# A change to a kernel

A Trainium2 kernel in raw Bass for eight cores. Each change is traced through the code before it is run; then its result is given, and at the end why.

## The inputs

From the reference program:

~~~python
kernel_name = 'mk_dlrm_tower_d1_rec_r8_fe93c4'
~~~

The reference program's inputs, by name, type and shape, before any split over the cores:

~~~text
dense_ctx: float32 [2048, 16]
ids: int32 [2048, 27]
tbl_0: float32 [1000, 128]
tbl_1: float32 [1250, 128]
tbl_2: float32 [1000, 128]
tbl_3: float32 [1000, 128]
tbl_4: float32 [12500, 128]
tbl_5: float32 [1250, 128]
tbl_6: float32 [1000, 128]
tbl_7: float32 [1000, 128]
tbl_8: float32 [12500, 128]
tbl_9: float32 [125000, 128]
tbl_10: float32 [12500, 128]
tbl_11: float32 [1000, 128]
tbl_12: float32 [1000, 128]
tbl_13: float32 [12500, 128]
tbl_14: float32 [12500, 128]
tbl_15: float32 [12500, 128]
tbl_16: float32 [1250, 128]
tbl_17: float32 [12500, 128]
tbl_18: float32 [1000, 128]
tbl_19: float32 [12500, 128]
tbl_20: float32 [1000, 128]
tbl_21: float32 [1000, 128]
tbl_22: float32 [1000, 128]
tbl_23: float32 [1000, 128]
tbl_24: float32 [12500, 128]
tbl_25: float32 [1000, 128]
tbl_26: float32 [1000, 128]
W_top1: float32 [367, 512]
b_top1: float32 [512]
W_top2: float32 [512, 256]
b_top2: float32 [256]
W_top3: float32 [256, 1]
~~~

## The kernel

This version passes the check below.

~~~python
from contextlib import ExitStack
import numpy as np
import concourse.bass as bass
from concourse import mybir
F32 = mybir.dt.float32
F32R = mybir.dt.float32r
I32 = mybir.dt.int32
ALU = mybir.AluOpType
ACT = mybir.ActivationFunctionType
P = 128
CORES = 8
BATCH = 2048
B = BATCH // CORES
HALVES = B // P
F = 27
D = 128
CTX = 16
H1, H2 = 512, 256
PAIRS = F * (F - 1) // 2
ROWS = 1000
CHUNKS = -(-ROWS // P)
ONE_HOT = (0, 2, 3, 6, 11, 12, 20, 21, 22, 23, 25, 26)
UNIT = 2
HOT_UNITS = len(ONE_HOT) // UNIT
RAW_SLOTS = 4
SPLIT_SLOTS = 4
HOT_SLOTS = 3
ACT_CHUNKS = (0, 2, 2, 1, 2, 2)
GATHERED = tuple(f for f in range(F) if f not in ONE_HOT)
SIZES = (4, 4, 4, 3)
assert sum(SIZES) == len(GATHERED)
ROW_ORDER = [(h, k) for h in range(HALVES) for k in range(len(SIZES))]
ROW_UNITS = [GATHERED[sum(SIZES[:k]):sum(SIZES[:k + 1])] for k in range(len(SIZES))]
COLUMNS = ONE_HOT + GATHERED
PACE = ((0, 0, 0, 0), (0, 0, 0, 0), (0, 1, 1, 1), (2, 2, 2),
        (3, 4, 4, 4), (5, 6, 6, 6), (7, 8, 8, 8), (9, 10, 10))
FS = 32
J = 4
DUPS = FS - F
COPIES = ((0, 32, 10, 0, 4), (1, 32, 14, 0, 4), (2, 32, 18, 0, 4), (3, F, 22, 0, 4))
OVER = ((2, 21, 5, 3, 1), (3, 21, 6, 0, 4), (0, 10, 21, 0, 4), (1, DUPS, 1, 0, 4), (2, 10, 25, 0, 2))
CTX_Q = 3
CTX_ROWS = slice(32 * CTX_Q + F, 32 * CTX_Q + FS)
CTX_J = J
CTX_PAD = DUPS * CTX_J - CTX
STRIP = P // 4
GROUPS = 8
BANKS = 8
X_BANKS = (0, 1)
GRAM_BANKS = (range(4, 8), range(0, 4))
L1_BANKS = (4, 5, 4, 5)
L2_BANKS = ((6, 7), (0, 1))
Y_BANK = 2
assert GROUPS * len(GRAM_BANKS[0]) == STRIP
ACT_SAMPLES = (0, 1)
DVE_SAMPLES = (2, 3)
T1 = H1 // P
T2 = H2 // P
W3_AT = T1 * H2
B1_AT = W3_AT + T2
B2_AT = B1_AT + T1
REST = B2_AT + T2
WHOLE_UNITS = 1
WHOLE = WHOLE_UNITS * UNIT
assert WHOLE <= RAW_SLOTS
FILLS = (("hot", 0), ("hot", 1), ("row", 0, 0), ("hot", 2), ("row", 0, 1), ("row", 0, 2), ("hot", 3),
         ("row", 0, 3), ("hot", 4), ("row", 1, 0), ("hot", 5), ("row", 1, 1), ("row", 1, 2), ("row", 1, 3))
def fills_of(h):
    return 1 + max(i for i, s in enumerate(FILLS) if s[0] == "hot" or s[1] <= h)
def build(nc, ids, hot_ids, ctx_t, tables, hot_tables, w1z, rest, out):
    ctx = ExitStack()
    with ctx:
        def sb(name, shape, dt=F32):
            return ctx.enter_context(nc.sbuf_tensor(name, shape, dt))
        def psum(name, shape):
            return ctx.enter_context(nc.psum_tensor(name, shape, F32))
        def sem(name):
            return ctx.enter_context(nc.semaphore(name))
        ident = sb("ident", [P, P])
        row_of = sb("row_of", [P, CHUNKS])
        minus_row = sb("minus_row", [P, CHUNKS])
        ids_sb = sb("ids_sb", [P, HALVES, F], I32)
        hot_ids_sb = sb("hot_ids_sb", [P, HOT_UNITS, UNIT * B], I32)
        raw = sb("raw", [P, RAW_SLOTS, CHUNKS * D])
        tab_hi = sb("tab_hi", [P, SPLIT_SLOTS, CHUNKS * D], F32R)
        tab_lo = sb("tab_lo", [P, SPLIT_SLOTS, CHUNKS * D], F32R)
        one_hot = sb("one_hot", [P, HOT_SLOTS, CHUNKS, UNIT * B], F32R)
        rows = sb("rows", [P, HALVES, len(GATHERED), D])
        x = sb("x", [P, B, FS])
        z = sb("z", [P, J, B])
        w1 = sb("w1", [P, J, H1])
        rest_sb = sb("rest_sb", [P, REST])
        h1 = sb("h1", [P, T1, B])
        h2 = sb("h2", [P, T2, B])
        y = sb("y", [1, B])
        banks = psum("banks", [P, BANKS, 512])
        y_ps = banks[0:1, Y_BANK, 0:B]
        def w2(k, c):
            return rest_sb[:, k * H2 + c * P:k * H2 + (c + 1) * P]
        def w3(c):
            return rest_sb[:, W3_AT + c:W3_AT + c + 1]
        def b1(t):
            return rest_sb[:, B1_AT + t:B1_AT + t + 1]
        def b2(c):
            return rest_sb[:, B2_AT + c:B2_AT + c + 1]
        ids_loaded = sem("ids_loaded")
        hot_ids_loaded = [sem(f"hot_ids_loaded{u}") for u in range(HOT_UNITS)]
        raw_loaded = [sem(f"raw_loaded{i}") for i in range(RAW_SLOTS)]
        w1_loaded = sem("w1_loaded")
        rest_loaded = sem("rest_loaded")
        ctx_loaded = sem("ctx_loaded")
        gathered = [[sem(f"gathered{h}_{k}") for k in range(len(SIZES))] for h in range(HALVES)]
        stored = sem("stored")
        ident_zero = sem("ident_zero")
        ident_done = sem("ident_done")
        row_done = sem("row_done")
        x_dups_done = sem("x_dups_done")
        oh_ready = sem("oh_ready")
        oh_act_ready = sem("oh_act_ready")
        distance_done = sem("distance_done")
        minus_row_done = sem("minus_row_done")
        hot_done = sem("hot_done")
        tab_hi_done = sem("tab_hi_done")
        tab_lo_done = sem("tab_lo_done")
        transposed = sem("transposed")
        x_out = sem("x_out")
        gram_ready = sem("gram_ready")
        z_under_act = sem("z_under_act")
        z_under_dve = sem("z_under_dve")
        z_act = sem("z_act")
        z_dve = sem("z_dve")
        l1_ready = sem("l1_ready")
        relu1_act = sem("relu1_act")
        relu1_dve = sem("relu1_dve")
        l2_ready = sem("l2_ready")
        relu2_act = sem("relu2_act")
        relu2_dve = sem("relu2_dve")
        y_ready = sem("y_ready")
        y_done = sem("y_done")
        def half(h):
            return slice(h * P, (h + 1) * P)
        def copy_pairs(engine, copy, h, samples, under, signal):
            src = banks[:, GRAM_BANKS[h][0]:GRAM_BANKS[h][-1] + 1, 0:GROUPS * 2 * F].rearrange(
                "p a (g e m) -> p e m a g", e=2, m=F)
            dst = z[:, :, half(h)].rearrange("p j (s a g) -> p s j a g", s=4, g=GROUPS)
            def place(s, rect):
                q, rows, column, j, n = rect
                return copy(dst[32 * q:32 * q + rows, s, j:j + n],
                            src[32 * s:32 * s + rows, s % 2, column:column + n])
            engine.wait_ge(gram_ready, h + 1)
            for s in samples:
                for rect in COPIES:
                    last = place(s, rect)
                last.then_inc(under, 1)
            for n, s in enumerate(samples):
                engine.wait_ge(under, len(samples) * h + n + 1)
                for rect in OVER:
                    last = place(s, rect)
            last.then_inc(signal, 1)
        block = ctx.enter_context(nc.Block())
        @block.sync
        def _(sp):
            def load_hot_ids(u):
                sp.dma_start(hot_ids_sb[:, u, :],
                             hot_ids[u:u + 1, :].to_broadcast([P, UNIT * B])).then_inc(hot_ids_loaded[u], 16)
            def load_table(i):
                before = i - RAW_SLOTS
                if 0 <= before < WHOLE:
                    sp.wait_ge(hot_done, before + 1)
                elif before >= 0:
                    sp.wait_ge(tab_lo_done, before - WHOLE + 1)
                sp.dma_start(raw[:, i % RAW_SLOTS, :], hot_tables[i, :, :]).then_inc(raw_loaded[i % RAW_SLOTS], 16)
            sp.dma_start(ids_sb[:, :, :], ids.rearrange("(h p) f -> p h f", p=P)).then_inc(ids_loaded, 16)
            load_hot_ids(0)
            for i in range(RAW_SLOTS):
                load_table(i)
                load_hot_ids(i + 1)
            load_hot_ids(5)
            sp.dma_start(z[CTX_ROWS, 0:CTX_J, :], ctx_t.rearrange("(r j) b -> r j b", j=CTX_J)).then_inc(ctx_loaded, 16)
            for i in range(RAW_SLOTS, len(ONE_HOT)):
                load_table(i)
            sp.dma_start(w1[:, :, :], w1z).then_inc(w1_loaded, 16)
            sp.dma_start(rest_sb[:, :], rest).then_inc(rest_loaded, 16)
            sp.wait_ge(y_done, 1)
            sp.dma_start(out.rearrange("b o -> o b"), y[:, :]).then_inc(stored, 16)
            sp.wait_ge(stored, 16)
        @block.gpsimd
        def _(pool):
            pool.memset(ident[:, :], 0.0).then_inc(ident_zero, 1)
            pool.wait_ge(ident_zero, 1)
            pool.affine_select(out=ident[:, :], in_=ident[:, :], compare_op=ALU.not_equal, fill=1.0,
                               base=0, pattern=[[-1, P]], channel_multiplier=1).then_inc(ident_done, 1)
            pool.iota(row_of[:, :], pattern=[[1, CHUNKS]], base=0, channel_multiplier=CHUNKS,
                      allow_small_or_imprecise_dtypes=True).then_inc(row_done, 1)
            pool.wait_ge(ids_loaded, 16)
            for portion, (h, k) in enumerate(ROW_ORDER):
                for f, tables_first in zip(ROW_UNITS[k], PACE[portion]):
                    if tables_first:
                        pool.wait_ge(hot_done, tables_first)
                    pool.indirect_dma_start(
                        out=rows[:, h, GATHERED.index(f), :], out_offset=None, in_=tables[f][:, :],
                        in_offset=bass.IndirectOffsetOnAxis(ap=ids_sb[:, h, f:f + 1], axis=0),
                    ).then_inc(gathered[h][k], 16)
        @block.vector
        def _(dve):
            def compare(u, chunks):
                dve.wait_ge(hot_ids_loaded[u], 16)
                if u >= HOT_SLOTS:
                    dve.wait_ge(hot_done, UNIT * (u - HOT_SLOTS + 1))
                for c in chunks:
                    dve.tensor_scalar(one_hot[:, u % HOT_SLOTS, c, :], hot_ids_sb[:, u, :],
                                      row_of[:, c:c + 1], None, ALU.is_equal).then_inc(oh_ready, 1)
            def split_table(i):
                dve.wait_ge(tab_hi_done, i - WHOLE + 1)
                slot = (i - WHOLE) % SPLIT_SLOTS
                dve.tensor_tensor(tab_lo[:, slot, :], raw[:, i % RAW_SLOTS, :], tab_hi[:, slot, :].bitcast(F32),
                                  ALU.subtract).then_inc(tab_lo_done, 1)
            def copy_dups():
                dve.wait_ge(x_out, FILLS.index(("hot", (DUPS - 1) // UNIT)) + 1)
                dve.tensor_copy(x[:, :, F:FS], x[:, :, 0:DUPS]).then_inc(x_dups_done, 1)
            def copy_z(h):
                copy_pairs(dve, dve.tensor_copy, h, DVE_SAMPLES, z_under_dve, z_dve)
            def relu1(h, t):
                if (h, t) == (0, 1):
                    dve.wait_ge(rest_loaded, 16)
                dve.wait_ge(l1_ready, T1 * h + t + 1)
                dve.tensor_scalar(h1[:, t, half(h)], banks[:, L1_BANKS[t], 0:P], b1(t), 0.0,
                                  ALU.add, ALU.max).then_inc(relu1_dve, 1)
            def relu2(h):
                dve.wait_ge(l2_ready, h + 1)
                dve.tensor_scalar(h2[:, 1, half(h)], banks[:, L2_BANKS[h][1], 0:P], b2(1), 0.0,
                                  ALU.add, ALU.max).then_inc(relu2_dve, 1)
            dve.wait_ge(row_done, 1)
            compare(0, range(8))
            compare(1, range(6))
            compare(2, range(6))
            split_table(2)
            split_table(3)
            compare(3, range(5))
            split_table(4)
            compare(3, range(5, 7))
            split_table(5)
            split_table(6)
            split_table(7)
            compare(4, range(6))
            split_table(8)
            split_table(9)
            compare(5, range(6))
            split_table(10)
            split_table(11)
            copy_dups()
            copy_z(0)
            copy_z(1)
            relu1(0, 1)
            relu1(0, 3)
            relu2(0)
            relu1(1, 1)
            relu1(1, 3)
            relu2(1)
            dve.wait_ge(y_ready, HALVES)
            dve.tensor_copy(y[:, :].rearrange("o (h i s) -> o h s i", h=HALVES, s=4),
                            y_ps.rearrange("o (h s i) -> o h s i", h=HALVES, s=4)).then_inc(y_done, 1)
        @block.scalar
        def _(act):
            act.wait_ge(row_done, 1)
            act.activation(minus_row[:, :], row_of[:, :], ACT.Copy, scale=-1.0).then_inc(minus_row_done, 1)
            def compare(u):
                act.wait_ge(minus_row_done, 1)
                act.wait_ge(hot_ids_loaded[u], 16)
                if u >= HOT_SLOTS:
                    act.wait_ge(hot_done, UNIT * (u - HOT_SLOTS + 1))
                chunks = range(CHUNKS - ACT_CHUNKS[u], CHUNKS)
                for c in chunks:
                    act.activation(one_hot[:, u % HOT_SLOTS, c, :], hot_ids_sb[:, u, :], ACT.Abs,
                                   bias=minus_row[:, c:c + 1]).then_inc(distance_done, 1)
                for n, c in enumerate(chunks):
                    act.wait_ge(distance_done, sum(ACT_CHUNKS[:u]) + n + 1)
                    at = one_hot[:, u % HOT_SLOTS, c, :]
                    act.activation(at, at.bitcast(F32), ACT.Relu, bias=1.0, scale=-1.0).then_inc(oh_act_ready, 1)
            def split_table(i):
                act.wait_ge(raw_loaded[i % RAW_SLOTS], 16 * (i // RAW_SLOTS + 1))
                if i - WHOLE >= SPLIT_SLOTS:
                    act.wait_ge(hot_done, i - SPLIT_SLOTS + 1)
                act.copy(tab_hi[:, (i - WHOLE) % SPLIT_SLOTS, :], raw[:, i % RAW_SLOTS, :]).then_inc(tab_hi_done, 1)
            def copy_x(unit, s0, ns, at):
                c = COLUMNS.index(unit[0])
                act.copy(x[:, s0:s0 + ns, c:c + len(unit)],
                         banks[:, X_BANKS[at % len(X_BANKS)], 0:len(unit) * ns].rearrange("p (f b) -> p b f", b=ns)
                         ).then_inc(x_out, 1)
            def copy_hot(u):
                act.wait_ge(hot_done, UNIT * (u + 1))
                copy_x(ONE_HOT[UNIT * u:UNIT * u + UNIT], 0, B, FILLS.index(("hot", u)))
            def copy_rows(h, k):
                act.wait_ge(transposed, ROW_ORDER.index((h, k)) + 1)
                copy_x(ROW_UNITS[k], h * P, P, FILLS.index(("row", h, k)))
            def copy_z(h):
                copy_pairs(act, act.copy, h, ACT_SAMPLES, z_under_act, z_act)
            def relu1(h, t):
                if (h, t) == (0, 0):
                    act.wait_ge(rest_loaded, 16)
                act.wait_ge(l1_ready, T1 * h + t + 1)
                act.activation(h1[:, t, half(h)], banks[:, L1_BANKS[t], 0:P], ACT.Relu,
                               bias=b1(t)).then_inc(relu1_act, 1)
            def relu2(h):
                act.wait_ge(l2_ready, h + 1)
                act.activation(h2[:, 0, half(h)], banks[:, L2_BANKS[h][0], 0:P], ACT.Relu,
                               bias=b2(0)).then_inc(relu2_act, 1)
            compare(1)
            compare(2)
            split_table(2)
            split_table(3)
            copy_hot(0)
            compare(3)
            split_table(4)
            split_table(5)
            copy_hot(1)
            split_table(6)
            copy_rows(0, 0)
            split_table(7)
            copy_hot(2)
            copy_rows(0, 1)
            split_table(8)
            copy_rows(0, 2)
            split_table(9)
            compare(4)
            copy_hot(3)
            copy_rows(0, 3)
            split_table(10)
            split_table(11)
            compare(5)
            copy_hot(4)
            copy_rows(1, 0)
            copy_hot(5)
            copy_rows(1, 1)
            copy_rows(1, 2)
            copy_rows(1, 3)
            copy_z(0)
            copy_z(1)
            relu1(0, 0)
            relu1(0, 2)
            relu2(0)
            relu1(1, 0)
            relu1(1, 2)
            relu2(1)
        @block.tensor
        def _(pe):
            def bank_free(fill):
                at = FILLS.index(fill)
                if at >= len(X_BANKS):
                    pe.wait_ge(x_out, at - len(X_BANKS) + 1)
                return banks[:, X_BANKS[at % len(X_BANKS)], :]
            def hot_unit(u):
                dst = bank_free(("hot", u))
                whole = u < WHOLE_UNITS
                for i in range(UNIT):
                    table = UNIT * u + i
                    slot = (table - WHOLE) % SPLIT_SLOTS
                    if whole:
                        pe.wait_ge(raw_loaded[table], 16)
                        parts = [raw[:, table, :]]
                    else:
                        pe.wait_ge(tab_lo_done, table - WHOLE + 1)
                        parts = [tab_hi[:, slot, :], tab_lo[:, slot, :]]
                    for c in range(CHUNKS):
                        if i == 0:
                            own = CHUNKS - ACT_CHUNKS[u]
                            if c < own:
                                pe.wait_ge(oh_ready, CHUNKS * u - sum(ACT_CHUNKS[:u]) + c + 1)
                            else:
                                pe.wait_ge(oh_act_ready, sum(ACT_CHUNKS[:u]) + c - own + 1)
                        hot = one_hot[:, u % HOT_SLOTS, c, i * B:(i + 1) * B]
                        if whole:
                            hot = hot.bitcast(F32)
                        for n, part in enumerate(parts):
                            last = pe.matmul(dst[:, i * B:(i + 1) * B], part[:, c * D:(c + 1) * D], hot,
                                             start=(c == n == 0), stop=(c == CHUNKS - 1 and n == len(parts) - 1))
                    last.then_inc(hot_done, 1)
            def row_unit(h, k):
                dst = bank_free(("row", h, k))
                if (h, k) == (0, 0):
                    pe.wait_ge(ident_done, 1)
                pe.wait_ge(gathered[h][k], 16 * len(ROW_UNITS[k]))
                for i, f in enumerate(ROW_UNITS[k]):
                    last = pe.transpose(dst[:, i * P:(i + 1) * P], rows[:, h, GATHERED.index(f), :], ident[:, :])
                last.then_inc(transposed, 1)
            def gram(h):
                pe.wait_ge(x_out, fills_of(h))
                if h == 0:
                    pe.wait_ge(x_dups_done, 1)
                for i in range(STRIP):
                    bank, at = GRAM_BANKS[h][i // GROUPS], i % GROUPS * 2 * F
                    for s in (0, 2):
                        s0 = h * P + 4 * i + s
                        last = pe.matmul(banks[32 * s:32 * s + 2 * FS, bank, at:at + 2 * F],
                                         x[:, s0:s0 + 2, :].rearrange("p b f -> p (b f)"), x[:, s0:s0 + 2, 0:F],
                                         start=True, stop=True)
                last.then_inc(gram_ready, 1)
            def wait_relu1(h, t):
                pe.wait_ge(relu1_dve if t % 2 else relu1_act, T1 // 2 * h + t // 2 + 1)
            def layer1(h, t):
                if (h, t) == (0, 0):
                    pe.wait_ge(w1_loaded, 16)
                    pe.wait_ge(ctx_loaded, 16)
                if t == 0:
                    pe.wait_ge(z_act, h + 1)
                    pe.wait_ge(z_dve, h + 1)
                if L1_BANKS[t] in L1_BANKS[:t]:
                    wait_relu1(h, t - 2)
                dst = banks[:, L1_BANKS[t], 0:P]
                for j in range(J):
                    last = pe.matmul(dst, w1[:, j, t * P:(t + 1) * P], z[:, j, half(h)],
                                     start=(j == 0), stop=(j == J - 1))
                last.then_inc(l1_ready, 1)
            def layer2(h, t):
                if (h, t) == (0, 0):
                    pe.wait_ge(rest_loaded, 16)
                wait_relu1(h, t)
                for c in range(T2):
                    last = pe.matmul(banks[:, L2_BANKS[h][c], 0:P], w2(t, c), h1[:, t, half(h)],
                                     start=(t == 0), stop=(t == T1 - 1))
                if t == T1 - 1:
                    last.then_inc(l2_ready, 1)
            def layer3(h):
                for c, done in enumerate((relu2_act, relu2_dve)):
                    pe.wait_ge(done, h + 1)
                    last = pe.matmul(y_ps[:, half(h)], w3(c), h2[:, c, half(h)], start=(c == 0), stop=(c == T2 - 1))
                last.then_inc(y_ready, 1)
            hot_unit(0)
            hot_unit(1)
            row_unit(0, 0)
            hot_unit(2)
            row_unit(0, 1)
            row_unit(0, 2)
            hot_unit(3)
            row_unit(0, 3)
            hot_unit(4)
            row_unit(1, 0)
            hot_unit(5)
            row_unit(1, 1)
            row_unit(1, 2)
            row_unit(1, 3)
            gram(0)
            gram(1)
            layer1(0, 0)
            layer1(0, 1)
            layer2(0, 0)
            layer1(0, 2)
            layer2(0, 1)
            layer1(0, 3)
            layer2(0, 2)
            layer2(0, 3)
            layer1(1, 0)
            layer1(1, 1)
            layer3(0)
            layer2(1, 0)
            layer1(1, 2)
            layer2(1, 1)
            layer1(1, 3)
            layer2(1, 2)
            layer2(1, 3)
            layer3(1)
def w1_rows():
    column = np.full((4, FS, J), -1)
    for q, rows, first, j, n in COPIES + OVER:
        column[q, :rows, j:j + n] = range(first, first + n)
    unused = PAIRS + CTX
    at = np.full((4, FS, J), unused)
    met = set()
    for cell in np.ndindex(*column.shape):
        a, b = sorted((COLUMNS[cell[1] % F], COLUMNS[column[cell]]))
        if column[cell] >= 0 and a != b and (a, b) not in met:
            met.add((a, b))
            at[cell] = a * F - a * (a + 1) // 2 + b - a - 1
    at[CTX_Q, F:FS, 0:CTX_J] = (PAIRS + np.arange(CTX + CTX_PAD).clip(max=CTX)).reshape(-1, CTX_J)
    assert sorted(at[at != unused]) == [*range(unused)]
    return at.reshape(P, J)
def by_strip(a):
    return a.reshape(len(a), -1, STRIP, 4).swapaxes(2, 3).reshape(len(a), -1)
def by_partition(a):
    return a.reshape(-1, P, a.shape[-1]).transpose(1, 0, 2).reshape(P, -1)
def kernel(**inputs):
    import concourse.bacc as bacc
    from concourse.bass_utils import run_bass_kernel_spmd as run
    nc = bacc.Bacc("TRN2", target_bir_lowering=False, num_devices=CORES)
    arrays = [{} for _ in range(CORES)]
    def given(name, of_core):
        for core in range(CORES):
            arrays[core]["in_" + name] = of_core[core]
        a = of_core[0]
        return nc.dram_tensor("in_" + name, a.shape, mybir.dt.from_np(a.dtype), kind="ExternalInput").ap()
    def repeated(name, a):
        return given(name, [np.ascontiguousarray(a)] * CORES)
    def split(name, a, axis, shape):
        return given(name, [np.ascontiguousarray(part).reshape(shape) for part in np.split(a, CORES, axis)])
    ids = np.asarray(inputs["ids"])
    w1 = np.asarray(inputs["W_top1"])
    padded = np.concatenate([w1, np.zeros((1, H1), w1.dtype)])
    rest = np.concatenate([by_partition(np.asarray(a).reshape(-1, n)) for a, n in (
        (inputs["W_top2"], H2), (inputs["W_top3"], 1), (inputs["b_top1"], 1), (inputs["b_top2"], 1))], 1)
    hot = [np.asarray(inputs[f"tbl_{f}"]) for f in ONE_HOT]
    pad = np.zeros((P * CHUNKS - ROWS, D), hot[0].dtype)
    hot_tables = np.stack([np.concatenate([t, pad]).reshape(P, CHUNKS * D) for t in hot])
    args = [split("ids", ids, 0, (B, F)),
            split("hot_ids", ids.T[list(ONE_HOT)], 1, (HOT_UNITS, UNIT * B)),
            split("ctx_t", by_strip(np.pad(np.asarray(inputs["dense_ctx"]).T, ((0, CTX_PAD), (0, 0)))), 1,
                  (CTX + CTX_PAD, B)),
            {f: repeated(f"tbl_{f}", inputs[f"tbl_{f}"]) for f in GATHERED},
            repeated("hot_tables", hot_tables), repeated("w1z", padded[w1_rows()]), repeated("rest", rest)]
    out = nc.dram_tensor("out_0", (B, 1), F32, kind="ExternalOutput").ap()
    build(nc, *args, out)
    r = run(nc, arrays, core_ids=list(range(CORES)))
    return np.concatenate([r.results[core]["out_0"] for core in range(CORES)])
~~~

## The check

Each version is built for the chip and then run in the instruction-level simulator with its race detector on. The run must end, and the outputs must be finite and agree with the reference within bounds. A version can fail by a data race, a semaphore race, a deadlock, NaN or inf, wrong values, a read of memory that it has not written, or a refusal by the build. The simulator fills memory that was never written with NaN and refuses most reads of bytes that still belong to an earlier tile.

## Change 1, to the kernel above

~~~diff
--- before.py
+++ after.py
@@ -48,9 +48,9 @@
 BANKS = 8
 X_BANKS = (0, 1)
 GRAM_BANKS = (range(4, 8), range(0, 4))
-L1_BANKS = (4, 5, 4, 5)
-L2_BANKS = ((6, 7), (0, 1))
-Y_BANK = 2
+L1_BANKS = GRAM_BANKS
+L2_BANKS = ((4, 5), (6, 7))
+Y_BANKS = (0, 1)
 assert GROUPS * len(GRAM_BANKS[0]) == STRIP
 ACT_SAMPLES = (0, 1)
 DVE_SAMPLES = (2, 3)
@@ -94,7 +94,8 @@
         h2 = sb("h2", [P, T2, B])
         y = sb("y", [1, B])
         banks = psum("banks", [P, BANKS, 512])
-        y_ps = banks[0:1, Y_BANK, 0:B]
+        def y_ps(h):
+            return banks[0:1, Y_BANKS[h], 0:P]
         def w2(k, c):
             return rest_sb[:, k * H2 + c * P:k * H2 + (c + 1) * P]
         def w3(c):
@@ -181,7 +182,7 @@
                 load_table(i)
             sp.dma_start(w1[:, :, :], w1z).then_inc(w1_loaded, 16)
             sp.dma_start(rest_sb[:, :], rest).then_inc(rest_loaded, 16)
-            sp.wait_ge(y_done, 1)
+            sp.wait_ge(y_done, HALVES)
             sp.dma_start(out.rearrange("b o -> o b"), y[:, :]).then_inc(stored, 16)
             sp.wait_ge(stored, 16)
         @block.gpsimd
@@ -224,8 +225,12 @@
                 if (h, t) == (0, 1):
                     dve.wait_ge(rest_loaded, 16)
                 dve.wait_ge(l1_ready, T1 * h + t + 1)
-                dve.tensor_scalar(h1[:, t, half(h)], banks[:, L1_BANKS[t], 0:P], b1(t), 0.0,
+                dve.tensor_scalar(h1[:, t, half(h)], banks[:, L1_BANKS[h][t], 0:P], b1(t), 0.0,
                                   ALU.add, ALU.max).then_inc(relu1_dve, 1)
+            def copy_y(h):
+                dve.wait_ge(y_ready, h + 1)
+                dve.tensor_copy(y[:, half(h)].rearrange("o (i s) -> o i s", s=4),
+                                y_ps(h).rearrange("o (s i) -> o i s", s=4)).then_inc(y_done, 1)
             def relu2(h):
                 dve.wait_ge(l2_ready, h + 1)
                 dve.tensor_scalar(h2[:, 1, half(h)], banks[:, L2_BANKS[h][1], 0:P], b2(1), 0.0,
@@ -253,13 +258,12 @@
             copy_z(1)
             relu1(0, 1)
             relu1(0, 3)
-            relu2(0)
             relu1(1, 1)
             relu1(1, 3)
+            relu2(0)
             relu2(1)
-            dve.wait_ge(y_ready, HALVES)
-            dve.tensor_copy(y[:, :].rearrange("o (h i s) -> o h s i", h=HALVES, s=4),
-                            y_ps.rearrange("o (h s i) -> o h s i", h=HALVES, s=4)).then_inc(y_done, 1)
+            copy_y(0)
+            copy_y(1)
         @block.scalar
         def _(act):
             act.wait_ge(row_done, 1)
@@ -299,7 +303,7 @@
                 if (h, t) == (0, 0):
                     act.wait_ge(rest_loaded, 16)
                 act.wait_ge(l1_ready, T1 * h + t + 1)
-                act.activation(h1[:, t, half(h)], banks[:, L1_BANKS[t], 0:P], ACT.Relu,
+                act.activation(h1[:, t, half(h)], banks[:, L1_BANKS[h][t], 0:P], ACT.Relu,
                                bias=b1(t)).then_inc(relu1_act, 1)
             def relu2(h):
                 act.wait_ge(l2_ready, h + 1)
@@ -338,9 +342,9 @@
             copy_z(1)
             relu1(0, 0)
             relu1(0, 2)
-            relu2(0)
             relu1(1, 0)
             relu1(1, 2)
+            relu2(0)
             relu2(1)
         @block.tensor
         def _(pe):
@@ -404,9 +408,7 @@
                 if t == 0:
                     pe.wait_ge(z_act, h + 1)
                     pe.wait_ge(z_dve, h + 1)
-                if L1_BANKS[t] in L1_BANKS[:t]:
-                    wait_relu1(h, t - 2)
-                dst = banks[:, L1_BANKS[t], 0:P]
+                dst = banks[:, L1_BANKS[h][t], 0:P]
                 for j in range(J):
                     last = pe.matmul(dst, w1[:, j, t * P:(t + 1) * P], z[:, j, half(h)],
                                      start=(j == 0), stop=(j == J - 1))
@@ -415,6 +417,8 @@
                 if (h, t) == (0, 0):
                     pe.wait_ge(rest_loaded, 16)
                 wait_relu1(h, t)
+                if (h, t) == (0, 0):
+                    wait_relu1(0, 1)
                 for c in range(T2):
                     last = pe.matmul(banks[:, L2_BANKS[h][c], 0:P], w2(t, c), h1[:, t, half(h)],
                                      start=(t == 0), stop=(t == T1 - 1))
@@ -423,7 +427,7 @@
             def layer3(h):
                 for c, done in enumerate((relu2_act, relu2_dve)):
                     pe.wait_ge(done, h + 1)
-                    last = pe.matmul(y_ps[:, half(h)], w3(c), h2[:, c, half(h)], start=(c == 0), stop=(c == T2 - 1))
+                    last = pe.matmul(y_ps(h), w3(c), h2[:, c, half(h)], start=(c == 0), stop=(c == T2 - 1))
                 last.then_inc(y_ready, 1)
             hot_unit(0)
             hot_unit(1)
@@ -443,21 +447,21 @@
             gram(1)
             layer1(0, 0)
             layer1(0, 1)
+            layer1(0, 2)
+            layer1(0, 3)
+            layer1(1, 0)
+            layer1(1, 1)
+            layer1(1, 2)
+            layer1(1, 3)
             layer2(0, 0)
-            layer1(0, 2)
             layer2(0, 1)
-            layer1(0, 3)
             layer2(0, 2)
             layer2(0, 3)
-            layer1(1, 0)
-            layer1(1, 1)
-            layer3(0)
             layer2(1, 0)
-            layer1(1, 2)
             layer2(1, 1)
-            layer1(1, 3)
             layer2(1, 2)
             layer2(1, 3)
+            layer3(0)
             layer3(1)
 def w1_rows():
     column = np.full((4, FS, J), -1)
~~~

### Trace

1. The hunks in order.
- Constants: `L1_BANKS = GRAM_BANKS` (banks 4..7 for half 0, 0..3 for half 1); `L2_BANKS` becomes (4,5) and (6,7); `Y_BANKS = (0, 1)` replaces `Y_BANK`.
- `y_ps` becomes a function of h over `banks[0:1, Y_BANKS[h], 0:P]`.
- SP waits `y_done` at `HALVES` = 2.
- DVE: `relu1` indexes `L1_BANKS[h][t]`; new `copy_y(h)`; `relu2(0)` moves after `relu1(1, 3)`; the joint y copy becomes two.
- ACT: the same index change in `relu1`; `relu2(0)` moves after `relu1(1, 2)`.
- PE: `layer1` loses its bank-reuse wait and takes the new index; `layer2(0,0)` gains `wait_relu1(0, 1)`; `layer3` writes `y_ps(h)`; all eight `layer1` calls come first, then eight `layer2`, then two `layer3`.

2. Names. `L1_BANKS[h][t]` indexes a `range`, so `range(4, 8)[3]` is 7 and `range(0, 4)[3]` is 3. The three users of `L1_BANKS` (both `relu1` and `layer1`) are all converted. `Y_BANK` was read only in the old `y_ps`. The old bare uses of `y_ps` were in `layer3` and the final copy; both now call it. No name is left dangling.

3. Layer 1 of half 0 over gram of half 0. Banks 4..7 hold `gram(0)`, read by `copy_z(0)` on ACT and DVE. Can `layer1(0, 1)` overwrite bank 5 before it is copied? `layer1(0, 0)` runs `pe.wait_ge(z_act, 1)` and `pe.wait_ge(z_dve, 1)`. Each increment sits on the last OVER copy of that engine, in a strict FIFO queue per the Trainium skill's PSUM page, so all earlier copies of that half are done. The other t values follow on the same PE stream. The waits cover all four banks.

4. Layer 1 of half 1 over gram of half 1. Banks 0..3 are read by `copy_z(1)`. `layer1(1, 0)` waits `z_act` >= 2 and `z_dve` >= 2. During `layer1(0, *)` the PE writes 4..7 while `copy_z(1)` reads 0..3: different banks. The earlier X fills in banks 0 and 1 were drained before gram by `pe.wait_ge(x_out, fills_of(h))`, where `fills_of(1)` is 14, the whole of FILLS.

5. The removed `wait_relu1(h, t - 2)`. It guarded reuse of 4 and 5 inside one half. Now t = 0..3 go to four distinct banks per half, and the halves are disjoint: 4,5,6,7 then 0,1,2,3. Nothing in layer 1 writes a bank that a `relu1` is still to read, so the removal leaves no gap within layer 1. Layer 2 and layer 3 must be examined for what they reuse.

6. Layer 2 of half 0 writes banks 4 and 5 at t=0, both c. Those hold L1 (0,0), read by ACT, and L1 (0,1), read by DVE. Does `layer2(0, 0)` wait for both? `wait_relu1(0, 0)` is `relu1_act` >= 2*0+0+1 = 1. The new line `wait_relu1(0, 1)` is `relu1_dve` >= 1. Both come before the `for c` loop. The bank 5 hazard is closed by the added line.

7. Layer 2 of half 1 writes banks 6 and 7, last read by `relu1(0, 2)` on ACT and `relu1(0, 3)` on DVE. Before `layer2(1, 0)`, the PE stream has run `layer2(0, 2)` with `relu1_act` >= 2 and `layer2(0, 3)` with `relu1_dve` >= 2. Those are exactly the two reads. While DVE and ACT run `relu2(0)` on 5 and 4, PE is on 6 and 7, so no bank is shared.

8. Layer 3. `y_ps(0)` is bank 0, holding L1 (1,0), read by ACT at `relu1_act` = 3. `layer2(1, 0)` waited 2*1+0+1 = 3. `y_ps(1)` is bank 1, holding L1 (1,1), read by DVE at `relu1_dve` = 3; `layer2(1, 1)` waited 2*1+0+1 = 3. Both precede layer 3 on PE. `copy_y(0)` on DVE reads bank 0 while `layer3(1)` writes bank 1: separate banks, so no collision even if they overlap.

9. Accumulation. Each group starts with `start` on its first matmul. Could the clearing of a 2 KiB bank, which the skill's PSUM page describes, hurt an open group? Layer 2 half 0 keeps one group in bank 4 and one in bank 5, interleaved over c but in different banks. Half 1 does the same in 6 and 7. Layer 3 has one group per bank. No bank holds two open groups.

10. Deadlock. PE needs nothing from `relu1` until all eight `layer1` have issued, only z signals. ACT order: `copy_z(0)`, `copy_z(1)`, four `relu1`, `relu2(0)`, `relu2(1)`.
- `copy_z(1)` needs `gram_ready` 2, which PE gives before layer 1.
- The `relu1` waits are `l1_ready` 1, 3, 5, 7 on ACT and 2, 4, 6, 8 on DVE, all within PE's unblocked run of eight.
- Layer 2 then needs counts up to 4 on each relu1 semaphore, given before either `relu2`.
- `relu2(0)` needs `l2_ready` 1; `relu2(1)` needs 2; PE reaches both before `layer3(0)` waits on `relu2_act` and `relu2_dve`.
- `copy_y(0)` waits `y_ready` 1, `copy_y(1)` 2.

A cycle does not form.

11. Counts. `l2_ready` rises once per half at t=3, total 2. `y_done` is raised by two DVE copies, and SP waits for 2, so the store follows both. Every counter touched is raised by one engine in queue order, so no wait can be met by a different increment.

12. Values in `copy_y`. Output element i*4+s of half h takes source s*32+i. The old copy was `(h i s)` from `(h s i)`, the same mapping per half. Shapes are [1, 32, 4] on both sides, strides 4-byte fp32, PSUM read by DVE, which is allowed. The two copies write y[0:128] and y[128:256], covering all 256 before the DMA reads.

13. First reads. `b2` and `w3` in `rest_sb` are under `rest_loaded`: ACT and DVE wait at their first `relu1`, PE at `layer2(0, 0)`. `h1[:, t, half(h)]` is written by the matching `relu1` and waited for by each `layer2(h, t)`. `h2` is waited for by `relu2_act` and `relu2_dve` at h+1.

14. Weighing. The riskiest new access is the write of bank 5 by `layer2(0, 0)` while DVE may still read L1 (0,1); `wait_relu1(0, 1)` closes it. The other reuses are closed by waits already passed on the PE stream. No fault was found, so the forecast is that the version passes.

Verdict before the run: it passes the check (chance of passing: 95 in 100).

### Result

The version passed the check. It also gave the right result on a Trainium2 chip.

## Why change 1 passed

A near version failed with a data race:

~~~text
PsumBankConflict: PSUM bank conflict (core 0): DVE READ(banks) and the earlier PE WRITE(banks) both use PSUM bank 0, partitions 0-31, and nothing orders them: the earlier instruction is PE instruction #386 and engine DVE is only synchronized with PE instructions through #384.
Prior Instruction I-983 :  PE Matmult wait:S[relu2_dve]>=2 out=[dt.float32@banks_set+128:[[4096, 1], [1, 128]]] in=[dt.float32@h2_set+384:[[512, 128], [1, 128]], dt.float32@rest_sb_set+1025:[[1032, 128], [1, 1]]] start_tensor_calc=False stop_tensor_calc=True tile_size=(128, 32) tile_position=(0, 0)  update:S[y_ready]++1
[cut]
~~~

From that version to this one:

~~~diff
--- before.py
+++ after.py
@@ -51,5 +51,5 @@
 L1_BANKS = GRAM_BANKS
 L2_BANKS = ((4, 5), (6, 7))
-Y_BANK = 0
+Y_BANKS = (0, 1)
 assert GROUPS * len(GRAM_BANKS[0]) == STRIP
 ACT_SAMPLES = (0, 1)
@@ -95,5 +95,6 @@
         y = sb("y", [1, B])
         banks = psum("banks", [P, BANKS, 512])
-        y_ps = banks[0:1, Y_BANK, 0:B]
+        def y_ps(h):
+            return banks[0:1, Y_BANKS[h], 0:P]
         def w2(k, c):
             return rest_sb[:, k * H2 + c * P:k * H2 + (c + 1) * P]
@@ -230,5 +231,5 @@
                 dve.wait_ge(y_ready, h + 1)
                 dve.tensor_copy(y[:, half(h)].rearrange("o (i s) -> o i s", s=4),
-                                y_ps[:, half(h)].rearrange("o (s i) -> o i s", s=4)).then_inc(y_done, 1)
+                                y_ps(h).rearrange("o (s i) -> o i s", s=4)).then_inc(y_done, 1)
             def relu2(h):
                 dve.wait_ge(l2_ready, h + 1)
@@ -427,5 +428,5 @@
                 for c, done in enumerate((relu2_act, relu2_dve)):
                     pe.wait_ge(done, h + 1)
-                    last = pe.matmul(y_ps[:, half(h)], w3(c), h2[:, c, half(h)], start=(c == 0), stop=(c == T2 - 1))
+                    last = pe.matmul(y_ps(h), w3(c), h2[:, c, half(h)], start=(c == 0), stop=(c == T2 - 1))
                 last.then_inc(y_ready, 1)
             hot_unit(0)
~~~

The place most easily broken is the new split of the output copy. `copy_y(0)` waits only `y_ready` 1, so DVE may read half 0's result while PE already runs `layer3(1)`. Nothing orders that read with the second `layer3`; only separate banks make it safe, and `Y_BANKS = (0, 1)` with `banks[0:1, Y_BANKS[h], 0:P]` gives them.

The near version used one bank for both halves, `Y_BANK = 0` with `y_ps[:, half(h)]`, so the halves were disjoint columns of that bank. Its message names a DVE read and a PE write of bank 0, partitions 0-31. The printed PE matmul waits `relu2_dve` >= 2 and writes at column 128, so it is the last matmul of `layer3(1)`; the DVE reader's line is cut, but the message has DVE synchronized only through #384, two before #386, so the reader has not waited for `y_ready` 2. The only DVE read of bank 0 on those partitions without that wait is `copy_y(0)`. The rule comes from the message and from the Trainium skill's PSUM page: two engines are kept apart by bank × quadrant, not by address.

The old kernel also had one y bank, but its single copy waited `y_ready` for `HALVES`, after both `layer3` calls.

The other reuses hold: `wait_relu1(0, 1)` covers bank 5 before `layer2(0, 0)`, and the layer 2 waits cover banks 6, 7, 0 and 1.

The trace in hindsight. The forecast was right. Step 8 decided it: `copy_y(0)` reads bank 0 while `layer3(1)` writes bank 1. Step 14 ranks bank 5 as the riskiest access; its wait does close that one, while the near run failed at the pair of step 8. Step 11 holds: each counter the change touches (`y_done`, `y_ready`, `l1_ready`, `l2_ready`, the relu counts) is raised by one engine. Steps 3 to 9, recounted, stand. Step 10's "only z signals" is incomplete, because `layer1(0, 0)` also waits for `w1_loaded` and `ctx_loaded`; SP issues those loads before it waits for any layer's result, so the finding of no cycle stands. The pass settles the bank, deadlock and output-order doubts under the checker, and the chip's result was right.

To carry over. When one final copy out of PSUM is split so that it overlaps a later matmul, check that the two parts lie in different banks (or quadrants), since disjoint columns of one bank still conflict.
